# A change to a kernel

A Trainium2 kernel in raw Bass. Each change is traced through the code before it is run; then its result is given, and at the end why.

## The inputs

From the reference program:

~~~python
kernel_name = 'mk_sandwich_d1_jaxref_r8_6d38cf'
~~~

The reference program's inputs, by name, type and shape:

~~~text
L0_attn_x: float32 [4, 1024, 256]
L0_attn_wq: float32 [256, 2048]
L0_attn_wk: float32 [256, 512]
L0_attn_wv: float32 [256, 64]
L0_attn_wo: float32 [256, 256]
L0_ffn_w_up_q: int32 [1024, 256]
L0_ffn_w_up_scale: float32 [1024, 4]
L0_ffn_b_up: float32 [1024]
L0_ffn_w_up_lora_a: float32 [256, 16]
L0_ffn_w_up_lora_b: float32 [16, 1024]
L0_ffn_w_down_q: int32 [256, 1024]
L0_ffn_w_down_scale: float32 [256, 16]
L0_ffn_b_down: float32 [256]
L0_ffn_w_down_lora_a: float32 [1024, 16]
L0_ffn_w_down_lora_b: float32 [16, 256]
~~~

## The kernel

This version passes the check below. Parts that the changes do not touch are left out, as marked.

~~~python
from contextlib import ExitStack
import numpy as np
import concourse.bass as bass
from concourse import mybir
F32 = mybir.dt.float32
F32R = mybir.dt.float32r
F16 = mybir.dt.float16
BF16 = mybir.dt.bfloat16
I32 = mybir.dt.int32
ALU = mybir.AluOpType
ACT = mybir.ActivationFunctionType
AX_X = mybir.AxisListType.X
P = 128
B, S, D = 4, 1024, 256
NH, NG, DQK, DV = 16, 4, 128, 16
REP = NH // NG
WIN, FRONT = 64, 32
HID, RANK = 1024, 16
QBLK = 64
THETA = 10000.0
EPS = 1e-5
CH = 512
NC = B * S // CH
HALVES = S // CH
KC = D // P
HC = HID // P
BLK = CH // WIN
KEYS = 2 * WIN + FRONT
SLOTS = NG * BLK // 2
VP = 3 * (DV + 1)
PSCALE = 2.0 ** 14
MASKED = -1e30
ROPES = NG * (REP + 1)
PER_CHUNK = {"rope": ROPES, "vt": 1, "vw": 1, "vf": 1, "ot": 2, "wo": 2, "xa": 2, "up": 8,
             "down": 4, "xn": 2, "wt": 3, "wu": 4, "wd": 4}
def rope(*tile):
    return ("rope", tile)
NOW, NEXT, LAST, SETUP = 0, 1, -1, "setup"
JOBS = {
# ... lines 40 to 56 left out
ROPE_ORDER = [job[1] for wanted in (NEXT, NOW) for n in range(SLOTS) for label, job in JOBS[n]
              if label == wanted and job[0] == "rope"]
ROPE_AT = {tile: n for n, tile in enumerate(ROPE_ORDER)}
JOBS = {n: [(label, (kind, ROPE_AT[k] if kind == "rope" else k)) for label, (kind, k) in jobs]
        for n, jobs in JOBS.items()}
ON_POOL = [ROPE_AT[tile] for tile in [("q", 2, h) for h in range(REP)] + [("q", 3, 0), ("q", 3, 1)]]
SETUP_JOBS = {4: [("wt", 0), ("wt", 1), ("wt", 2)], 6: [("wu", 0)], 7: [("wu", 1)], 8: [("wu", 2)],
              9: [("wu", 3)], 11: [("wd", 0)], 12: [("wd", 1)], 13: [("wd", 2)], 14: [("wd", 3)]}
PROLOGUE = [job for n in range(SLOTS) for job in JOBS[n] if job[0] == NEXT]
EPILOGUE = [(LAST, (kind, n)) for kind, n in [("ot", 0), ("wo", 0), ("ot", 1), ("wo", 1), ("xa", 0)]
            + [("up", n) for n in range(4)] + [("xa", 1), ("down", 0), ("down", 1)]
            + [("up", n) for n in range(4, 8)] + [("down", 2), ("down", 3)]]
BANKS = 4
LN = 3
FIRST, MIDDLE, FINAL = "first", "middle", "final"
def jobs_of(body, slot):
    found = [j for j in JOBS[slot] if not (body == FIRST and j[0] == LAST)
             and not (body == FINAL and j[0] == NEXT)]
    if body == FIRST:
        found = [(SETUP, j) for j in SETUP_JOBS.get(slot, [])] + found
    return found
def plan_banks(jobs, before):
    n, plan = len(jobs), []
    held = dict(enumerate(before))
    for i, job in enumerate(jobs):
        bank = (i - n) % BANKS
        plan.append((job, bank, held.get(bank)))
        held[bank] = job
    return plan, [held[b] for b in range(BANKS)]
def older(jobs):
    return [(label if label == SETUP else label - 1, job) for label, job in jobs]
def build(nc, x, wq, wk, wv, wo, up_q, up_scale, b_up, up_a, up_b, down_q, down_scale, b_down,
          down_a, down_b, tables, mask01, mask2, ident32, ident16, out):
    ctx = ExitStack()
    with ctx:
        def sb(name, shape, dt=F32):
            return ctx.enter_context(nc.sbuf_tensor(name, shape, dt))
        def sem(name):
            return ctx.enter_context(nc.semaphore(name))
# ... lines 96 to 100 left out
        wdn_hl = [sb(f"wdn_{p}", [P, HC, D], F32R) for p in "hl"]
# ... lines 102 to 110 left out
        xa = sb("xa", [P, 4, D])
# ... lines 112 to 131 left out
        x2_hl = [sb(f"x2_{p}", [P, HC, CH // 2], F32R) for p in "hl"]
        scratch = sb("scratch", [P, 4608])
        zn = scratch[:, 0:1024].rearrange("p (t d) -> p t d", t=4)
        x1 = scratch[:, 1024:2048].rearrange("p (t d) -> p t d", t=4)
        yo = scratch[:, 2048:3072].rearrange("p (t d) -> p t d", t=4)
        x2f = scratch[:, 3072:4096].rearrange("p (b n) -> p b n", b=2)
# ... lines 138 to 156 left out
        ring = [ctx.enter_context(nc.psum_tensor(f"ring{b}", [P, CH], F32)) for b in range(BANKS)]
        ps_s = ctx.enter_context(nc.psum_tensor("ps_s", [P, 2, 512], F32))
        ps_t = ctx.enter_context(nc.psum_tensor("ps_t", [P, 1024], F32))
# ... lines 160 to 183 left out
        shift_done = [sem(f"ln{i}_shift") for i in range(4)]
# ... lines 185 to 187 left out
        x1n_done = sem("x1_normalised")
        x2h_done = sem("hidden_high_done")
        x2l_done = sem("hidden_low_done")
# ... lines 191 to 206 left out
        WSEQ = ["wk", "wq0", "wv", "wq1", "wq2", "wq3", "wo"]
# ... lines 208 to 211 left out
        def count(c, label, kind, n):
            if label == SETUP:
                return n + 1
            per = PER_CHUNK[kind]
            return c * per + (label * per + n + 1)
        def half_of(c, label):
            return (c + label) % HALVES
        def sets(c, n):
            return c * SLOTS + (n + 1)
        def over_chunks(e, body_of):
            body_of(0, FIRST)
            with e.Fori(1, NC - 1) as c:
                body_of(c, MIDDLE)
            body_of(NC - 1, FINAL)
        def planned(body):
            jobs = [j for n in range(SLOTS) for j in jobs_of(body, n)]
            plan, tail = plan_banks(jobs, older(PROLOGUE[-BANKS:]))
            by_slot, at = [], 0
            for n in range(SLOTS):
                k = len(jobs_of(body, n))
                by_slot.append(plan[at:at + k])
                at += k
            return by_slot, tail
# ... lines 235 to 237 left out
        def values_after(n, jobs):
            if n == 1:
                return 1
            work = sum({"ot": 1, "xa": 1, "xn": 1, "down": 6}.get(plan[0][1][0], 3) for plan in jobs[:-1])
            return len(jobs) - 1 if work >= 6 else len(jobs)
        def held(e, q, value):
            e.wait_ge(q, value)
            e.sem_inc(gates[e.engine], 1)
        block = ctx.enter_context(nc.Block())
        @block.sync
        def _(sp):
            def load_x(c, waited):
                if waited:
                    sp.wait_ge(done["xn"], count(c, NOW, "xn", 1))
                    sp.dma_start(xa[:, :, :], x_v[bass.ds(c + 1, 1)].rearrange("a p t d -> p (a t) d")).then_inc(ld_x, 16)
                else:
                    sp.dma_start(xa[:, :, :], x_v[0]).then_inc(ld_x, 16)
            def load_tables(c, label):
                src = tables[bass.ds(half_of(c, label), 1)] if not isinstance(c, int) else \
                    tables[half_of(c, label):half_of(c, label) + 1]
                sp.dma_start(cs[:, :, :], src.rearrange("a p t n -> p (a t) n")).then_inc(ld_cs, 16)
            def load_masks(c, label):
                src = mask01[bass.ds(half_of(c, label), 1)] if not isinstance(c, int) else \
                    mask01[half_of(c, label):half_of(c, label) + 1]
                sp.dma_start(m01[:, :, :], src.rearrange("a p t n -> p (a t) n")).then_inc(ld_m, 16)
            def load_wq(g):
                if g >= 2:
                    sp.wait_ge(w_lo, WSEQ.index(f"wq{g - 2}") + 1)
                sp.dma_start(wq_st[:, g % 2, :, :],
                             wq.rearrange("(k p) n -> p k n", p=P)[:, :, g * 512:(g + 1) * 512]
                             ).then_inc(ld_w[f"wq{g}"], 16)
            def store(c, f):
                sp.wait_ge(x1_free, c * 2 + (f - 2 + 2))
                at = out_v[bass.ds(c - 1, 1), f].rearrange("a p t d -> p (a t) d")
                sp.dma_start(at, yo[:, 2 * f:2 * f + 2, :]).then_inc(stored[f], 16)
            def setup_loads():
# ... lines 274 to 285 left out
                for hh in range(2):
                    sp.dma_start(wo_st[:, hh, :], wo.rearrange("(a hh d) n -> hh a d n", hh=2, d=DV)[hh]
                                 ).then_inc(ld_w["wo"], 16)
                sp.dma_start(bup[:, :], b_up.rearrange("(k p) -> p k", p=P), allow_slow_non_contiguous=True
                             ).then_inc(ld_w["small"], 16)
# ... lines 291 to 297 left out
            def setup_loads_late():
                sp.wait_ge(w_lo, len(WSEQ))
                sp.dma_start(deq.bitcast(I32).rearrange("p (k n) -> p k n", k=HC),
                             up_q.rearrange("(k p) n -> p k n", p=P)).then_inc(ld_w["upq"], 16)
                sp.wait_ge(padded, 1)
                sp.dma_start(upb_st[0:RANK, :], up_b).then_inc(ld_w["rank"], 16)
                sp.dma_start(dnb_st[0:RANK, :], down_b).then_inc(ld_w["rank"], 16)
            def setup_loads_last():
                sp.wait_ge(done["wu"], 4)
                sp.dma_start(deq.bitcast(I32).rearrange("p (k n) -> p k n", k=KC),
                             down_q.rearrange("(k p) n -> p k n", p=P)).then_inc(ld_w["downq"], 16)
# ... lines 309 to 330 left out
            over_chunks(sp, body_of)
            sp.wait_ge(x1_free, NC * 2 - 1)
            sp.dma_start(x1, x_v[NC - 1]).then_inc(ld_x1, 16)
            store(NC, 0)
            store(NC, 1)
            for q in stored:
                sp.wait_ge(q, 16 * (NC + 1))
        @block.tensor
        def _(pe):
            PASSES = ((0, 0), (0, 1), (1, 0))
            def claim(c, before):
                if before is not None:
                    label, (kind, n) = before
                    held(pe, taken[kind], count(c, label, kind, n))
            def scores(c, n, body):
# ... lines 346 to 355 left out
                for bb in range(2):
# ... lines 357 to 360 left out
                    for pr in range(2):
                        mm = pe.matmul(ps_s[:, bb, pr * KEYS:(pr + 1) * KEYS],
                                       qrot[:, g % 2, blk, 2 * pr:2 * pr + 2, :].rearrange("p r q -> p (r q)"),
                                       kwin[:, g, blk, :],
                                       start=False, stop=True, skip_group_check=True)
                mm.then_inc(s_done, 1)
            def transposes(c, m, body):
                pe.wait_ge(exp_done, sets(c, m))
                if body != FIRST or m:
                    pe.wait_ge(pl_done, sets(c, m - 1))
                for k in range(4):
                    pe.transpose(ps_t[:, k * P:(k + 1) * P], prob[:, k, 0:P], id32[:, :])
                pe.wait_ge(pf_done, sets(c, m))
                if body != FIRST or m >= 2:
                    pe.wait_ge(os_done, sets(c, m - 2))
                pe.transpose(ps_t[:, 4 * P:5 * P], pfront[:, :], id32[:, :]).then_inc(t_done, 1)
            def values(c, m, body):
                g, s = divmod(m % SLOTS, NG)
                last = body == FINAL and m == SLOTS - 1
                pe.wait_ge(pl_done, sets(c, m if last else m + 1))
                if last:
                    pe.wait_ge(os_done, sets(c, m - 1))
                if m == 0:
# ... lines 384 to 387 left out
                diag = vdiag[:, 0, g, :]
                pe.matmul(ps_v, ph[:, 4 * P:5 * P], diag, start=True, stop=False,
                          skip_group_check=True)
                pe.matmul(ps_v.rearrange("p (k n) -> p k n", n=VP)[:, :, 0:lo], pl[:, 4 * P:5 * P],
                          diag.rearrange("p (k n) -> p k n", n=VP)[:, :, 0:lo], start=False, stop=False,
                          skip_group_check=True)
                for k in range(4):
                    w = vwin[:, 2 * s + k // 2, g, :]
                    pe.matmul(ps_v[:, k * VP:(k + 1) * VP], ph[:, k * P:(k + 1) * P], w,
                              start=False, stop=False, skip_group_check=True)
                    mm = pe.matmul(ps_v[:, k * VP:k * VP + lo], pl[:, k * P:(k + 1) * P], w[:, 0:lo],
                                   start=False, stop=True, skip_group_check=True)
                mm.then_inc(pv_done, 1)
            def three_passes(to, terms, start=True):
                for i, (a, b) in enumerate(terms):
                    for j, (pa, pb) in enumerate(PASSES):
                        mm = pe.matmul(to, a[pa], b[pb], start=start and i == 0 and j == 0,
                                       stop=i == len(terms) - 1 and j == len(PASSES) - 1)
                return mm
            def job(c, plan):
                (label, (kind, n)), bank, before = plan
                claim(c, before)
                to = ring[bank]
                if kind == "rope":
                    tile = ROPE_ORDER[n]
                    if n == 0:
                        pe.wait_ge(taken["xn"], count(c, label, "xn", KC - 1))
                    if isinstance(c, int) and c + label == 0:
                        name = "wk" if tile[0] == "k" else f"wq{tile[1]}"
                        pe.wait_ge(w_lo, WSEQ.index(name) + 1)
                    if tile[0] == "k":
                        w, at = wk_hl, tile[1] * DQK
                    else:
                        w, at = wq_hl, (tile[1] * REP + tile[2]) * DQK
                    mm = three_passes(to[:, :], [([t[:, k, at:at + DQK] for t in w], [t[:, k, :] for t in xt_hl])
                                                 for k in range(KC)])
                elif kind == "xn":
                    pe.wait_ge(xn_done, c * 1 + (label + 1))
                    if isinstance(c, int) and c < 0:
                        pe.wait_ge(ld_w["ident"], 16)
                    for t in range(4):
                        mm = pe.transpose(to[:, t * P:(t + 1) * P], xa[:, t, n * P:(n + 1) * P], id32[:, :])
                elif kind == "vt":
                    if isinstance(c, int) and c < 0:
# ... lines 432 to 441 left out
                elif kind == "ot":
                    pe.wait_ge(o_done, c * NG + (label + 1) * NG + (n if isinstance(c, int) and c == NC else 0))
                    for b in range(4):
                        mm = pe.transpose(to[:, b * P:(b + 1) * P], oall[:, 4 * n + b, :], id32[:, :])
                elif kind == "wo":
                    pe.wait_ge(taken["ot"], count(c, label, "ot", n))
                    for i in range(2):
                        t = 2 * n + i
                        mm = three_passes(to[:, i * D:(i + 1) * D],
                                          [([o[:, hh, t * P:(t + 1) * P] for o in ot_hl], [w[:, hh, :] for w in wo_hl])
                                           for hh in range(2)])
                elif kind == "xa":
                    pe.wait_ge(x1n_done, c * 2 + (2 * label + n + 1))
                    for k in range(KC):
                        for i in range(2):
                            mm = pe.transpose(to[:, (2 * k + i) * P:(2 * k + i + 1) * P],
                                              zn[:, 2 * n + i, k * P:(k + 1) * P], id32[:, :])
                elif kind == "up":
                    f, h0 = n // 4, 2 * (n % 4)
                    if n % 4 == 0:
                        pe.wait_ge(taken["xa"], count(c, label, "xa", f))
                    for i in range(2):
                        at = (h0 + i) * P
                        mm = three_passes(to[:, i * 256:(i + 1) * 256],
                                          [([w[:, k, at:at + P] for w in wup_hl],
                                            [o[:, k, f * 256:(f + 1) * 256] for o in ot_hl]) for k in range(KC)])
                elif kind == "down":
                    pe.wait_ge(x2l_done, count(c, label, "up", 4 * (n // 2) + 3))
                    i = n % 2
                    mm = three_passes(to[:, 0:D], [([o[:, k, i * P:(i + 1) * P] for o in x2_hl],
                                                    [w[:, k, :] for w in wdn_hl]) for k in range(HC)])
                elif kind == "wt":
                    pe.wait_ge(ld_w["small"], 96)
                    blocks = [upa_st[:, k, :] for k in range(KC)] if n == 0 else \
                        [dna_st[:, 4 * (n - 1) + k, :] for k in range(4)]
                    for i, a in enumerate(blocks):
                        mm = pe.transpose(to[0:RANK, i * P:(i + 1) * P], a, id32[:, :])
                elif kind == "wu":
                    if n == 0:
                        pe.wait_ge(taken["wt"], 3)
                        pe.wait_ge(ld_w["rank"], 32)
                        pe.wait_ge(deq_done, 1)
                    k, hh = n // 2, n % 2
                    pe.matmul(to[:, :], upa_t[:, k * P:(k + 1) * P], upb_st[:, hh * 512:(hh + 1) * 512],
                              start=True, stop=False, skip_group_check=True)
                    for i in range(4):
                        t = deq.rearrange("p (k n) -> p k n", k=HC)[:, 4 * hh + i, k * P:(k + 1) * P]
                        mm = pe.matmul(to[:, i * P:(i + 1) * P], t, id32[:, :], start=False, stop=True,
                                       skip_group_check=True)
                elif kind == "wd":
                    if n == 0:
                        pe.wait_ge(deq_done, 2)
                    for i in range(2):
# ... lines 495 to 497 left out
                        for o in range(KC):
                            t = deq.rearrange("p (k n) -> p k n", k=KC)[:, o, h * P:(h + 1) * P]
                            mm = pe.matmul(to[:, i * D + o * P:i * D + (o + 1) * P], t, id32[:, :],
                                           start=False, stop=True, skip_group_check=True)
                mm.then_inc(done[kind], 1)
            def body_of(c, body):
                slots, _ = planned(body)
                for n in range(SLOTS):
# ... lines 506 to 514 left out
                    for plan in jobs[at:]:
                        job(c, plan)
            for plan in prologue:
                job(-1, plan)
            over_chunks(pe, body_of)
            transposes(NC - 1, SLOTS - 1, FINAL)
            for i, plan in enumerate(epilogue):
                if 1 <= i < 3:
                    values(NC - 1, SLOTS - 3 + i, FINAL)
                job(NC, plan)
        def hi_lo(kind, n, bank):
            to = ring[bank][:, :]
            if kind == "xn":
                return [t[:, n, :] for t in xt_hl], to
            if kind == "xa":
                return [t[:, :, n * 256:(n + 1) * 256] for t in ot_hl], to.rearrange("p (k n) -> p k n", k=KC)
            if kind == "ot":
                return [t[:, :, n * 256:(n + 1) * 256].rearrange("p h (b q) -> p b h q", q=WIN) for t in ot_hl], \
                    to.rearrange("p (b h q) -> p b h q", b=4, h=2)
            if kind == "wu":
                return [t[:, n // 2, (n % 2) * 512:(n % 2 + 1) * 512] for t in wup_hl], to
            return [t[:, 2 * n:2 * n + 2, :] for t in wdn_hl], to.rearrange("p (k n) -> p k n", k=2)
        def value_parts():
            return vrest.rearrange("p (w g d) -> p w g d", g=NG, d=DV), \
                [vwin[:, :, :, i * (DV + 1):i * (DV + 1) + DV] for i in range(3)]
        def rotated_queries(n):
            _, g, h = ROPE_ORDER[n]
            return [qrot[:, g % 2, :, h, :]] + [t[:, n % 2, :].rearrange("p (b n) -> p b n", n=WIN)
                                                for t in (straight, turned)]
        def weight(name):
            if name[:2] == "wv":
                return [(wv_st[:, k, :], [t[:, k, :] for t in wv_hl]) for k in range(KC)]
            if name[:2] == "wo":
                return [(wo_st[:, k, :], [t[:, k, :] for t in wo_hl]) for k in range(2)]
            if name[:2] == "wk":
                src, parts, at = wk_st, wk_hl, 0
            else:
                g = int(name[2])
                src, parts, at = wq_st[:, g % 2, :, :], wq_hl, g * 512
            return [(src[:, k, :].rearrange("p (h f t) -> p h t f", h=4, t=2),
                     [t[:, k, at:at + 512].rearrange("p (h t f) -> p h t f", h=4, t=2) for t in parts])
                    for k in range(KC)]
        @block.scalar
        def _(act):
            def exp(c, n):
                act.wait_ge(max_done, sets(c, n))
                if not (isinstance(c, int) and c == 0 and n == 0):
                    act.wait_ge(t_done, sets(c, n - 1))
                for k in range(4):
                    e = nc.scalar.activation(prob[:, k, :],
                                             ps_s[:, k // 2, (k % 2) * KEYS:(k % 2 + 1) * KEYS],
                                             ACT.Exp, bias=nmax[:, n % 2, k:k + 1])
                e.then_inc(exp_done, 1)
            def prob_high(c, m):
                act.wait_ge(t_done, sets(c, m))
                nc.scalar.activation(p_hl[0][:, m % 2, :], ps_t[:, 0:5 * P], ACT.Copy, scale=PSCALE
                                     ).then_inc(ph_done, 1)
            def split_weight(name):
                i = WSEQ.index(name)
                act.wait_ge(ld_w[name], 32 if name == "wo" else 16)
                for src, parts in weight(name):
                    e = nc.scalar.activation(parts[0], src, ACT.Copy)
                e.then_inc(w_hi, 1)
            def item(c, plan):
                (label, (kind, n)), bank, _ = plan
                ps = ring[bank]
                act.wait_ge(done[kind], count(c, label, kind, n))
                if kind == "rope":
                    if not (isinstance(c, int) and c + label == 0 and n < 2):
                        act.wait_ge(rot_done, count(c, label, kind, n - 2))
                    nc.scalar.activation(turned[0:64, n % 2, :], ps[64:128, :], ACT.Copy)
                    nc.scalar.activation(turned[64:128, n % 2, :], ps[0:64, :], ACT.Copy).then_inc(swapped, 1)
                elif kind == "vt":
                    if isinstance(c, int) and c < 0:
                        act.wait_ge(zeroed, 1)
                    else:
                        nc.scalar.activation(vt[:, 0:WIN], vt[:, CH:CH + WIN], ACT.Copy).then_inc(v_carry, 1)
                        act.wait_ge(v_carry, c + (label + 0))
                    nc.scalar.activation(vtf[:, :].rearrange("p (k n) -> p k n", k=4),
                                         ps[0:64, 0:FRONT].unsqueeze(1).broadcast_to([64, 4, FRONT]), ACT.Copy)
                    nc.scalar.activation(vt[:, WIN:], ps[0:64, :], ACT.Copy).then_inc(taken["vt"], 1)
                elif kind == "vw":
                    nc.scalar.activation(vwin[:, :, :, 0:DV], ps[:, :].rearrange("p (w g d) -> p w g d", g=NG, d=DV),
                                         ACT.Copy).then_inc(high["vw"], 1)
                elif kind == "vf":
                    nc.scalar.activation(vfp[:, 0, :], ps[:, 0:64], ACT.Copy).then_inc(high["vf"], 1)
                elif kind == "wo":
                    act.wait_ge(shift_done[1], count(c, label, "wo", n))
                    for i in range(2):
                        e = normalise(1, zn[:, 2 * n + i, :], ps[:, i * D:(i + 1) * D], 2 * n + i)
                    e.then_inc(taken["wo"], 1)
                elif kind == "up":
                    if n >= 2:
                        act.wait_ge(x2l_done, count(c, label, kind, n - 2))
                    for i in range(2):
                        h = 2 * (n % 4) + i
                        e = nc.scalar.activation(x2f[:, n % 2, i * 256:(i + 1) * 256], ps[:, i * 256:(i + 1) * 256],
                                                 ACT.Relu, bias=bup[:, h:h + 1])
                    e.then_inc(taken["up"], 1)
                elif kind == "wt":
                    act.wait_ge(padded, 1)
                    if n == 0:
                        nc.scalar.activation(upa_t[0:RANK, :], ps[0:RANK, 0:256], ACT.Copy).then_inc(taken["wt"], 1)
                    else:
                        nc.scalar.activation(dna_t[0:RANK, (n - 1) * 512:n * 512], ps[0:RANK, :], ACT.Copy
                                             ).then_inc(taken["wt"], 1)
                else:
                    parts, src = hi_lo(kind, n, bank)
                    nc.scalar.activation(parts[0], src, ACT.Copy).then_inc(high[kind], 1)
            def normalise(i, to, src, t):
                return nc.scalar.activation(to, src, ACT.Identity, bias=nmr[:, i, t:t + 1], scale=rstd[:, i, t:t + 1])
            def normalise_x1(c):
                for f in range(2):
                    act.wait_ge(shift_done[2], c * 2 + (2 * LAST + f + 1))
                    for t in (2 * f, 2 * f + 1):
                        e = normalise(2, zn[:, t, :], x1[:, t, :], t)
                    e.then_inc(x1n_done, 1)
            def normalise_y(c, label, n):
                act.wait_ge(shift_done[3], c * 2 + (2 * label + n + 1))
                for i in range(2):
                    t = 2 * n + i
                    e = normalise(3, yo[:, t, :], yo[:, t, :], t)
                e.then_inc(y_norm, 1)
            def body_of(c, body):
                slots, _ = planned(body)
                for n in range(SLOTS):
                    if body != FIRST or n:
                        prob_high(c, n - 1)
                    exp(c, n)
                    if n:
                        for (label, (kind, k)), _, _ in slots[n - 1]:
                            if kind == "down" and k % 2:
                                normalise_y(c, label, k // 2)
                    for plan in sorted(slots[n], key=lambda plan: plan[0][1] == ("wo", 1)):
                        if plan[0][1][0] != "down":
                            item(c, plan)
                    if body == FIRST and n in after_slot:
                        split_weight(after_slot[n])
                    if n == 6 and body != FIRST:
                        normalise_x1(c)
            for plan, name in zip(prologue, before_job):
                if name:
                    split_weight(name)
                item(-1, plan)
            act.wait_ge(ld_w["small"], 96)
            over_chunks(act, body_of)
            prob_high(NC - 1, SLOTS - 1)
            for plan in epilogue:
                kind, n = plan[0][1]
                if kind != "down":
                    item(NC, plan)
                    if (kind, n) == ("wo", 1):
                        normalise_x1(NC)
                elif n % 2:
                    normalise_y(NC, LAST, n // 2)
        @block.vector
        def _(dve):
            V = nc.vector
            def maxima(c, n):
                dve.wait_ge(s_done, sets(c, n))
                V.tensor_reduce(nmax[:, n % 2, :].rearrange("p (b r) -> p b r", b=2),
                                ps_s[:, :, 0:2 * KEYS].rearrange("p b (r k) -> p b r k", r=2),
                                AX_X, ALU.max, negate=True).then_inc(max_done, 1)
            def prob_low(c, m):
                dve.wait_ge(ph_done, sets(c, m))
                V.scalar_tensor_tensor(p_hl[1][:, m % 2, :], ps_t[:, 0:5 * P], PSCALE, p_hl[0][:, m % 2, :],
                                       ALU.mult, ALU.subtract).then_inc(pl_done, 1)
            def sum_parts(c, m, body):
                m = m % SLOTS if m >= 0 else m
                g, s = divmod(m % SLOTS, NG)
                dve.wait_ge(pv_done, sets(c, m))
                if s == 0 and not (body == FIRST and m == 0):
                    dve.wait_ge(o_done, c * NG + (m // NG))
                V.tensor_reduce(osum[:, s, :, :], ps_v.rearrange("p (k a n) -> p k n a", k=4, a=3),
                                AX_X, ALU.add).then_inc(os_done, 1)
            def normalise_heads(c, m, body):
                m = m % SLOTS if m >= 0 else m
                g, s = divmod(m % SLOTS, NG)
                by_halves = body == FINAL and m // NG == NG - 1
                if s < NG - 1 and not (by_halves and s == 1):
                    return
                dve.wait_ge(os_done, sets(c, m))
                s0 = NG // 2 if by_halves and s == NG - 1 else 0
                outs, blocks = slice(4 * s0, 4 * s + 4), slice(2 * s0, 2 * s + 2)
                some = osum[:, :, :, :].rearrange("p s k n -> p (s k) n")[:, outs, :]
                V.reciprocal(rsum[:, outs].unsqueeze(2), some[:, :, DV:DV + 1]).then_inc(r_done, 1)
                dve.wait_ge(r_done, c * NG + (m // NG + 1 + (s0 > 0)))
                if g == 0 and body != FIRST:
                    dve.wait_ge(done["ot"], count(c, LAST, "ot", 1))
                V.tensor_tensor(oall[:, blocks, g * 32:(g + 1) * 32].rearrange("p b (r d) -> p b r d", r=2),
                                some[:, :, 0:DV].rearrange("p (b r) d -> p b r d", r=2),
                                rsum[:, outs].rearrange("p (b r) -> p b r", r=2).unsqueeze(3).broadcast_to(
                                    [P, 2 * (s - s0 + 1), 2, DV]),
                                ALU.mult).then_inc(o_done, 1)
            def ln_stats(i, srcs, t0, before):
                q, n = ln_step[i], len(srcs)
                for t, src in enumerate(srcs):
                    e = V.bn_stats(st[:, i, t0 + t, :], src)
                e.then_inc(q, 1)
                held(dve, q, before + 1)
                for t in range(n):
                    e = V.bn_aggr(mv[:, i, t0 + t, :], st[:, i, t0 + t, :])
                e.then_inc(q, 1)
                dve.wait_ge(q, before + 2)
                V.tensor_scalar(minus_mean[:, i, t0:t0 + n].unsqueeze(2), mv[:, i, t0:t0 + n, 0:1], -1.0, None,
                                ALU.mult)
                V.tensor_scalar(vareps[:, i, t0:t0 + n].unsqueeze(2), mv[:, i, t0:t0 + n, 1:2], EPS, None,
                                ALU.add).then_inc(q, 1)
            def stats_x(c, label):
                dve.wait_ge(ld_x, c * 16 + 16 * (label + 1))
                ln_stats(0, [xa[:, t, :] for t in range(4)], 0, c * LN + LN * label)
            def normalise_x(c, label):
                dve.wait_ge(rstd_done[0], c + (label + 1))
                for t in range(4):
                    e = V.tensor_scalar(xa[:, t, :], xa[:, t, :], mv[:, 0, t, 0:1], rstd[:, 0, t:t + 1],
                                        ALU.subtract, ALU.mult)
                e.then_inc(xn_done, 1)
            def stats_x1(c, f):
                dve.wait_ge(x1_done, c * 2 + (2 * LAST + f + 1))
                ln_stats(2, [x1[:, 2 * f + i, :] for i in range(2)], 2 * f, c * (2 * LN) + (2 * LAST + f) * LN)
            def split_weight(name):
                i = WSEQ.index(name)
                dve.wait_ge(w_hi, i + 1)
                for src, parts in weight(name):
                    e = V.tensor_tensor(parts[1], src, parts[0], ALU.subtract)
                e.then_inc(w_lo, 1)
            def dequant(n):
                q, w = (up_q, down_q)[n], deq.bitcast(I32)
                dve.wait_ge(ld_w[("upq", "downq")[n]], 16)
                dve.wait_ge(ld_w["small"], 96)
                tiles, sc = ((HC, scu), (KC, scd))[n]
                wide = 2048 // tiles
                for k in range(tiles):
                    v = w[:, k * wide:(k + 1) * wide].rearrange("p (b n) -> p b n", n=QBLK)
                    o = deq[:, k * wide:(k + 1) * wide].rearrange("p (b n) -> p b n", n=QBLK)
                    e = V.scalar_tensor_tensor(o, v, -7.5, sc[:, k, :].unsqueeze(2).broadcast_to([P, wide // QBLK, QBLK]),
                                               ALU.add, ALU.mult)
                e.then_inc(deq_done, 1)
            def cosines(c, label, n, bank):
                dve.wait_ge(swapped, count(c, label, "rope", n))
                if n == 0:
                    dve.wait_ge(ld_cs, c * 16 + 16 * (label + 1))
                if not (isinstance(c, int) and c + label == 0 and n < 2):
                    dve.wait_ge(rot_done, count(c, label, "rope", n - 2))
                V.tensor_tensor(straight[:, n % 2, :], ring[bank][:, :], cs[:, 0, :], ALU.mult
                                ).then_inc(taken["rope"], 1)
# ... lines 761 to 798 left out
            def item(c, plan):
                (label, (kind, n)), bank, _ = plan
                ps = ring[bank]
                if kind == "rope":
                    cosines(c, label, n, bank)
                elif kind in ("xn", "ot", "xa", "wu", "wd"):
                    dve.wait_ge(high[kind], count(c, label, kind, n))
                    parts, src = hi_lo(kind, n, bank)
                    V.tensor_tensor(parts[1], src, parts[0], ALU.subtract).then_inc(taken[kind], 1)
                elif kind == "vw":
                    dve.wait_ge(high["vw"], count(c, label, kind, n))
                    if not (isinstance(c, int) and c == 0):
                        dve.wait_ge(v_wide, c * 2)
                    else:
                        dve.wait_ge(zeroed, 1)
                    rest, part = value_parts()
                    V.tensor_tensor(rest, ps[:, :].rearrange("p (w g d) -> p w g d", g=NG, d=DV), part[0],
                                    ALU.subtract).then_inc(taken["vw"], 1)
                elif kind == "vf":
                    dve.wait_ge(high["vf"], count(c, label, kind, n))
                    V.tensor_tensor(vfrest[:, :], ps[:, 0:64], vfp[:, 0, :], ALU.subtract).then_inc(taken["vf"], 1)
                elif kind == "wo":
                    dve.wait_ge(done["wo"], count(c, label, kind, n))
                    ln_stats(1, [ps[:, i * D:(i + 1) * D] for i in range(2)], 2 * n, count(c, label, kind, n - 1) * LN)
                elif kind == "up":
                    dve.wait_ge(taken["up"], count(c, label, kind, n))
                    V.tensor_copy(x2_hl[0][:, 2 * (n % 4):2 * (n % 4) + 2, :],
                                  x2f[:, n % 2, :].rearrange("p (k n) -> p k n", k=2)).then_inc(x2h_done, 1)
                elif kind == "down":
                    dve.wait_ge(done["down"], count(c, label, kind, n))
                    f, i = divmod(n, 2)
                    if i == 0:
                        dve.wait_ge(stored[f], c * 16 + (16 * label + 16))
                    V.tensor_tensor(yo[:, n, :], ps[:, 0:D], bdn[:, :], ALU.add).then_inc(taken["down"], 1)
                    if i == 1:
                        dve.wait_ge(taken["down"], count(c, label, kind, n))
                        ln_stats(3, [yo[:, 2 * f + i, :] for i in range(2)], 2 * f, c * (2 * LN) + (2 * label + f) * LN)
            def front_values(c):
                b = c * 5
                dve.wait_ge(taken["vf"], count(c, NOW, "vf", 0))
                V.tensor_copy(vfp[:, 1, :], vfrest[:, :]).then_inc(v_step, 1)
                dve.wait_ge(v_step, b + 1)
                V.tensor_tensor(vfp[:, 2, :], vfrest[:, :], vfp[:, 1, :], ALU.subtract).then_inc(v_step, 1)
                dve.wait_ge(v_step, b + 2)
                half = half_of(c, NOW)
                for t in range(4):
                    rows = slice(32 * t, 32 * t + 32)
                    if isinstance(c, int):
                        to = vdiag[rows, half, :, t * VP:(t + 1) * VP]
                    else:
# ... lines 849 to 853 left out
            def flush(c, keep=0):
                while len(waiting) > keep:
                    label, n = waiting.pop(0)
                    if n not in ON_POOL:
                        rotate(c, label, n)
            def items(c, plans, keep=1):
                for plan in plans:
                    label, (kind, n) = plan[0]
                    if kind == "rope":
                        flush(c, keep)
                        waiting.append((label, n))
                    item(c, plan)
# ... lines 866 to 910 left out
                e = V.memset(vdiag[32 * t:32 * t + 32, :, :, t * VP + DV:t * VP + DV + 1], 1.0)
            e.then_inc(zeroed, 1)
            stats_x(-1, NEXT)
            normalise_x(-1, NEXT)
            for plan, name in zip(prologue, before_job):
                if name:
                    split_weight(name)
                items(-1, [plan], keep=0)
            over_chunks(dve, body_of)
            normalise_heads(NC - 1, SLOTS - 3, FINAL)
            prob_low(NC - 1, SLOTS - 1)
            for i, plan in enumerate(epilogue):
                item(NC, plan)
                if i < 2:
                    sum_parts(NC - 1, SLOTS - 2 + i, FINAL)
                if i == 1:
                    normalise_heads(NC - 1, SLOTS - 1, FINAL)
                if plan[0][1] == ("wo", 1):
                    stats_x1(NC, 0)
                    stats_x1(NC, 1)
        @block.gpsimd
        def _(pool):
            G = nc.gpsimd
            def item(c, plan):
                label, (kind, n) = plan[0]
                if kind == "rope":
                    pool.wait_ge(swapped, count(c, label, "rope", n))
                    if n == 0:
                        pool.wait_ge(ld_cs, c * 16 + 16 * (label + 1))
                    G.tensor_tensor(turned[:, n % 2, :], turned[:, n % 2, :], cs[:, 1, :], ALU.mult
                                    ).then_inc(sin_done, 1)
                elif kind == "up":
                    pool.wait_ge(x2h_done, count(c, label, kind, n))
                    k = 2 * (n % 4)
                    G.tensor_tensor(x2_hl[1][:, k:k + 2, :], x2f[:, n % 2, :].rearrange("p (k n) -> p k n", k=2),
                                    x2_hl[0][:, k:k + 2, :], ALU.subtract).then_inc(x2l_done, 1)
                elif kind == "down" and n % 2:
                    power(3, n - 1, 2, c * 2 + (2 * label + n // 2))
                elif kind == "wo":
                    power(1, 2 * n, 2, count(c, label, kind, n - 1))
            def residual(c, plan):
                label, (kind, n) = plan[0]
                if n == 0:
                    pool.wait_ge(ld_x1, c * 16 + 16 * (label + 1))
                pool.wait_ge(taken["wo"], count(c, label, kind, n))
                G.tensor_tensor(x1[:, 2 * n:2 * n + 2, :], x1[:, 2 * n:2 * n + 2, :], zn[:, 2 * n:2 * n + 2, :],
                                ALU.add).then_inc(x1_done, 1)
            def power(i, t0, n, before):
                pool.wait_ge(ln_step[i], before * LN + LN)
                G.tensor_tensor(rstd[:, i, t0:t0 + n], vareps[:, i, t0:t0 + n], minus_half[:, 0:n], ALU.pow
                                ).then_inc(rstd_done[i], 1)
                pool.wait_ge(rstd_done[i], before + 1)
                G.tensor_tensor(nmr[:, i, t0:t0 + n], minus_mean[:, i, t0:t0 + n], rstd[:, i, t0:t0 + n], ALU.mult
                                ).then_inc(shift_done[i], 1)
            def power_x(c, label):
                power(0, 0, 4, c + label)
            def power_x1(c, f):
                power(2, 2 * f, 2, c * 2 + (2 * LAST + f))
            def gather_front(c, n):
                pool.wait_ge(exp_done, sets(c, n))
                if not (isinstance(c, int) and c == 0 and n == 0):
                    pool.wait_ge(t_done, sets(c, n - 1))
                pool.sem_inc(gates[pool.engine], 1)
                G.tensor_copy(pfront[:, :].rearrange("p (k n) -> p k n", k=4), prob[:, :, P:KEYS]
                              ).then_inc(pf_done, 1)
            def rotate(c, label, n):
                g = ROPE_ORDER[n][1]
                pool.wait_ge(sin_done, count(c, label, "rope", n))
                pool.wait_ge(taken["rope"], count(c, label, "rope", n))
                pool.wait_ge(rot_done, count(c, label, "rope", n - 1))
                if g >= 2 or not (isinstance(c, int) and c + label == 0):
                    pool.wait_ge(s_done, c * SLOTS + (label * SLOTS + NG * g - NG))
                G.tensor_tensor(*rotated_queries(n), ALU.add).then_inc(rot_done, 1)
            def window_values(c):
                rest, part = value_parts()
                held(pool, taken["vw"], count(c, NOW, "vw", 0))
                G.tensor_copy(part[1], rest).then_inc(v_wide, 1)
                pool.wait_ge(v_wide, c * 2 + 1)
                G.tensor_tensor(part[2], rest, part[1], ALU.subtract).then_inc(v_wide, 1)
            def finish(c, label, n):
                pool.wait_ge(y_norm, c * 2 + (2 * label + n + 1))
                G.tensor_tensor(yo[:, 2 * n:2 * n + 2, :], yo[:, 2 * n:2 * n + 2, :], x1[:, 2 * n:2 * n + 2, :],
                                ALU.add).then_inc(x1_free, 1)
            def body_of(c, body):
                slots, _ = planned(body)
                for n in range(SLOTS):
# ... lines 997 to 1003 left out
                    if body == FIRST and n == 3:
                        pool.wait_ge(w_lo, len(WSEQ))
                        pool.wait_ge(v_wide, 2)
                        G.memset(scratch[:, 2048:4608], 0.0).then_inc(padded, 1)
                    if n:
                        for (label, (kind, k)), _, _ in slots[n - 1]:
                            if kind == "down" and k % 2:
                                finish(c, label, k // 2)
                    if n == 8 and body != FINAL:
                        power_x(c, NEXT)
                    if n == 6 and body != FIRST:
                        power_x1(c, 1)
                    for plan in slots[n]:
                        item(c, plan)
                    if n == 5 and body != FIRST:
                        power_x1(c, 0)
                    for plan in slots[n]:
                        if plan[0][1][0] == "wo":
                            residual(c, plan)
            pool.wait_ge(zeroed, 1)
            power_x(-1, NEXT)
            for plan in prologue:
                item(-1, plan)
            over_chunks(pool, body_of)
            for plan in epilogue:
                item(NC, plan)
                kind, n = plan[0][1]
                if kind == "wo":
                    residual(NC, plan)
                    if n == 1:
                        power_x1(NC, 0)
                        power_x1(NC, 1)
                if kind == "down" and n % 2:
                    finish(NC, LAST, n // 2)
def constants():
    freq = (1.0 / THETA ** (np.arange(0, DQK, 2)[:DQK // 2].astype(np.float32) / DQK)).astype(np.float32)
    ang = np.outer(np.arange(S, dtype=np.float32), freq).T
    scale = np.float32(float(DQK) ** -0.25)
    cos, sin = np.cos(ang) * scale, np.sin(ang) * scale
    tables = np.stack([np.concatenate([cos, cos]), np.concatenate([-sin, sin])], 1)
    tables = tables.reshape(P, 2, HALVES, CH).transpose(2, 0, 1, 3)
    q = np.arange(P) % WIN
    half_masks = []
    for blk in range(3):
        row = WIN * blk + q[:, None]
        band_keys = WIN * (blk - 1) + np.arange(2 * WIN)[None, :]
        band = (band_keys >= 0) & (band_keys <= row) & (band_keys > row - WIN)
        front_keys = np.arange(FRONT)[None, :]
        front = front_keys <= row - WIN
        ok = np.concatenate([band, front], 1)
        half_masks.append(np.tile(np.where(ok, 0.0, MASKED), (1, 2)))
    mask01 = np.stack([np.stack([half_masks[0], half_masks[1]], 1), np.stack([half_masks[2]] * 2, 1)])
    return (np.ascontiguousarray(tables, dtype=np.float32), mask01, half_masks[2], np.eye(P))
_INS = ["L0_attn_x", "L0_attn_wq", "L0_attn_wk", "L0_attn_wv", "L0_attn_wo", "L0_ffn_w_up_q",
        "L0_ffn_w_up_scale", "L0_ffn_b_up", "L0_ffn_w_up_lora_a", "L0_ffn_w_up_lora_b", "L0_ffn_w_down_q",
        "L0_ffn_w_down_scale", "L0_ffn_b_down", "L0_ffn_w_down_lora_a", "L0_ffn_w_down_lora_b"]
def kernel(**inputs):
# ... lines 1061 to 1068 left out
    args = [nc.dram_tensor(f"in_{k}", a.shape, mybir.dt.from_np(a.dtype), kind="ExternalInput").ap()
            for k, a in arrays.items()]
    out = nc.dram_tensor("out", (B, S, D), F32, kind="ExternalOutput").ap()
# ... lines 1072 to 1075 left out
~~~

## The check

Each version is built for the chip and then run in the instruction-level simulator with its race detector on. The run must end, and the outputs must be finite and agree with the reference within bounds. A version can fail by a data race, a semaphore race, a deadlock, NaN or inf, wrong values, a read of memory that it has not written, or a refusal by the build. The simulator fills memory that was never written with NaN and refuses most reads of bytes that still belong to an earlier tile. The race detector takes semaphore waits and drains, with what follows from them, as order. Queue order serves between TensorE's matmuls and transposes, except in the row-tile case below; on another engine it does not order a compute instruction's write after an earlier compute instruction's read, whatever the distance. It also counts as data races, when nothing orders them, two engines on one PSUM bank and 32-partition quadrant, reads included; two matmuls from different row tiles of one tiling mode into one bank and quadrant; and two Pool instructions in which different Q7 cores both read or both write the same 16 partitions, the cores being counted from each operand's start partition. A wait on an engine's compute instruction covers its earlier compute instructions. Most reads of SBUF or PSUM bytes last written under another tensor's name are refused, padding included.

## Change 1, to the kernel above

~~~diff
--- before.py
+++ after.py
@@ -398,11 +398,11 @@
                     mm = pe.matmul(ps_v[:, k * VP:k * VP + lo], pl[:, k * P:(k + 1) * P], w[:, 0:lo],
                                    start=False, stop=True, skip_group_check=True)
                 mm.then_inc(pv_done, 1)
-            def three_passes(to, terms, start=True):
+            def three_passes(to, terms, first=True, last=True):
                 for i, (a, b) in enumerate(terms):
                     for j, (pa, pb) in enumerate(PASSES):
-                        mm = pe.matmul(to, a[pa], b[pb], start=start and i == 0 and j == 0,
-                                       stop=i == len(terms) - 1 and j == len(PASSES) - 1)
+                        mm = pe.matmul(to, a[pa], b[pb], start=first and i == 0 and j == 0,
+                                       stop=last and i == len(terms) - 1 and j == len(PASSES) - 1)
                 return mm
             def job(c, plan):
                 (label, (kind, n)), bank, before = plan
@@ -466,10 +466,13 @@
                                           [([w[:, k, at:at + P] for w in wup_hl],
                                             [o[:, k, f * 256:(f + 1) * 256] for o in ot_hl]) for k in range(KC)])
                 elif kind == "down":
-                    pe.wait_ge(x2l_done, count(c, label, "up", 4 * (n // 2) + 3))
-                    i = n % 2
-                    mm = three_passes(to[:, 0:D], [([o[:, k, i * P:(i + 1) * P] for o in x2_hl],
-                                                    [w[:, k, :] for w in wdn_hl]) for k in range(HC)])
+                    f, i = divmod(n, 2)
+                    for k in range(0, HC, 2):
+                        if i == 0:
+                            pe.wait_ge(x2l_done, count(c, label, "up", 4 * f + k // 2))
+                        mm = three_passes(to[:, 0:D], [([o[:, j, i * P:(i + 1) * P] for o in x2_hl],
+                                                        [w[:, j, :] for w in wdn_hl]) for j in (k, k + 1)],
+                                          first=k == 0, last=k == HC - 2)
                 elif kind == "wt":
                     pe.wait_ge(ld_w["small"], 96)
                     blocks = [upa_st[:, k, :] for k in range(KC)] if n == 0 else \
@@ -537,6 +540,9 @@
         def value_parts():
             return vrest.rearrange("p (w g d) -> p w g d", g=NG, d=DV), \
                 [vwin[:, :, :, i * (DV + 1):i * (DV + 1) + DV] for i in range(3)]
+        def hidden_parts(n):
+            k = 2 * (n % 4)
+            return [t[:, k:k + 2, :] for t in x2_hl], x2f[:, n % 2, :].rearrange("p (k n) -> p k n", k=2)
         def rotated_queries(n):
             _, g, h = ROPE_ORDER[n]
             return [qrot[:, g % 2, :, h, :]] + [t[:, n % 2, :].rearrange("p (b n) -> p b n", n=WIN)
@@ -623,12 +629,11 @@
                     nc.scalar.activation(parts[0], src, ACT.Copy).then_inc(high[kind], 1)
             def normalise(i, to, src, t):
                 return nc.scalar.activation(to, src, ACT.Identity, bias=nmr[:, i, t:t + 1], scale=rstd[:, i, t:t + 1])
-            def normalise_x1(c):
-                for f in range(2):
-                    act.wait_ge(shift_done[2], c * 2 + (2 * LAST + f + 1))
-                    for t in (2 * f, 2 * f + 1):
-                        e = normalise(2, zn[:, t, :], x1[:, t, :], t)
-                    e.then_inc(x1n_done, 1)
+            def normalise_x1(c, f):
+                act.wait_ge(shift_done[2], c * 2 + (2 * LAST + f + 1))
+                for t in (2 * f, 2 * f + 1):
+                    e = normalise(2, zn[:, t, :], x1[:, t, :], t)
+                e.then_inc(x1n_done, 1)
             def normalise_y(c, label, n):
                 act.wait_ge(shift_done[3], c * 2 + (2 * label + n + 1))
                 for i in range(2):
@@ -651,7 +656,8 @@
                     if body == FIRST and n in after_slot:
                         split_weight(after_slot[n])
                     if n == 6 and body != FIRST:
-                        normalise_x1(c)
+                        normalise_x1(c, 0)
+                        normalise_x1(c, 1)
             for plan, name in zip(prologue, before_job):
                 if name:
                     split_weight(name)
@@ -661,12 +667,14 @@
             prob_high(NC - 1, SLOTS - 1)
             for plan in epilogue:
                 kind, n = plan[0][1]
+                if (kind, n) == ("wo", 1):
+                    normalise_x1(NC, 0)
                 if kind != "down":
                     item(NC, plan)
-                    if (kind, n) == ("wo", 1):
-                        normalise_x1(NC)
-                elif n % 2:
-                    normalise_y(NC, LAST, n // 2)
+                if (kind, n) == ("xa", 0):
+                    normalise_x1(NC, 1)
+                if (kind, n) in (("up", 7), ("down", 3)):
+                    normalise_y(NC, LAST, n // 4)
         @block.vector
         def _(dve):
             V = nc.vector
@@ -729,6 +737,11 @@
                     e = V.tensor_scalar(xa[:, t, :], xa[:, t, :], mv[:, 0, t, 0:1], rstd[:, 0, t:t + 1],
                                         ALU.subtract, ALU.mult)
                 e.then_inc(xn_done, 1)
+            def hidden_low(c, label, job):
+                n = job[1]
+                dve.wait_ge(x2h_done, count(c, label, "up", n))
+                parts, src = hidden_parts(n)
+                V.tensor_tensor(parts[1], src, parts[0], ALU.subtract).then_inc(x2l_done, 1)
             def stats_x1(c, f):
                 dve.wait_ge(x1_done, c * 2 + (2 * LAST + f + 1))
                 ln_stats(2, [x1[:, 2 * f + i, :] for i in range(2)], 2 * f, c * (2 * LN) + (2 * LAST + f) * LN)
@@ -822,8 +835,8 @@
                     ln_stats(1, [ps[:, i * D:(i + 1) * D] for i in range(2)], 2 * n, count(c, label, kind, n - 1) * LN)
                 elif kind == "up":
                     dve.wait_ge(taken["up"], count(c, label, kind, n))
-                    V.tensor_copy(x2_hl[0][:, 2 * (n % 4):2 * (n % 4) + 2, :],
-                                  x2f[:, n % 2, :].rearrange("p (k n) -> p k n", k=2)).then_inc(x2h_done, 1)
+                    parts, src = hidden_parts(n)
+                    V.tensor_copy(parts[0], src).then_inc(x2h_done, 1)
                 elif kind == "down":
                     dve.wait_ge(done["down"], count(c, label, kind, n))
                     f, i = divmod(n, 2)
@@ -920,14 +933,17 @@
             normalise_heads(NC - 1, SLOTS - 3, FINAL)
             prob_low(NC - 1, SLOTS - 1)
             for i, plan in enumerate(epilogue):
+                if plan[0][1] == ("wo", 1):
+                    stats_x1(NC, 0)
                 item(NC, plan)
+                if plan[0][1][0] == "up":
+                    hidden_low(NC, *plan[0])
+                if plan[0][1] == ("xa", 0):
+                    stats_x1(NC, 1)
                 if i < 2:
                     sum_parts(NC - 1, SLOTS - 2 + i, FINAL)
                 if i == 1:
                     normalise_heads(NC - 1, SLOTS - 1, FINAL)
-                if plan[0][1] == ("wo", 1):
-                    stats_x1(NC, 0)
-                    stats_x1(NC, 1)
         @block.gpsimd
         def _(pool):
             G = nc.gpsimd
@@ -941,9 +957,8 @@
                                     ).then_inc(sin_done, 1)
                 elif kind == "up":
                     pool.wait_ge(x2h_done, count(c, label, kind, n))
-                    k = 2 * (n % 4)
-                    G.tensor_tensor(x2_hl[1][:, k:k + 2, :], x2f[:, n % 2, :].rearrange("p (k n) -> p k n", k=2),
-                                    x2_hl[0][:, k:k + 2, :], ALU.subtract).then_inc(x2l_done, 1)
+                    parts, src = hidden_parts(n)
+                    G.tensor_tensor(parts[1], src, parts[0], ALU.subtract).then_inc(x2l_done, 1)
                 elif kind == "down" and n % 2:
                     power(3, n - 1, 2, c * 2 + (2 * label + n // 2))
                 elif kind == "wo":
@@ -1026,13 +1041,12 @@
                 item(-1, plan)
             over_chunks(pool, body_of)
             for plan in epilogue:
-                item(NC, plan)
                 kind, n = plan[0][1]
+                if kind != "up":
+                    item(NC, plan)
                 if kind == "wo":
                     residual(NC, plan)
-                    if n == 1:
-                        power_x1(NC, 0)
-                        power_x1(NC, 1)
+                    power_x1(NC, n)
                 if kind == "down" and n % 2:
                     finish(NC, LAST, n // 2)
 def constants():
~~~

### Trace

1. Hunks in order.
 - `three_passes`: `start` becomes `first`, and a new `last` gates `stop`.
 - PE "down": one wait on `x2l_done` becomes four waits for i == 0 and none for i == 1; k runs in pairs.
 - `hidden_parts(n)`: names slices of x2_hl and x2f.
 - Scalar: `normalise_x1(c, f)` is split by f; the body calls both; the epilogue places f=0 before item ("wo",1) and f=1 after ("xa",0); `normalise_y` goes after ("up",7) and ("down",3).
 - Vector: new `hidden_low`; "up" uses hidden_parts; epilogue `stats_x1` moves, and hidden_low follows each up.
 - Pool: "up" uses hidden_parts; the epilogue skips "up"; `power_x1(NC, n)` follows each residual.

2. Epilogue order: ot0, wo0, ot1, wo1, xa0, up0-3, xa1, down0, down1, up4-7, down2, down3. PE issues in this order and is not edited there.

3. PE down counts. `count(c,label,"up",4f+k//2)` with per 8 gives, in the epilogue (c=4, label=-1), 32-8+4f+k/2+1, so 25..28 for f=0 and 29..32 for f=1. x2l_done rises once per up. k pair (0,1) is written by up 4f, since `k = 2 * (n % 4)`. So each wait covers its two slices, provided increments run in order on one engine. For n odd there are no waits, but n-1 ran earlier on PE with the full count, and PE waits are in order. Does every body issue down n-1 before down n? ROPE_ORDER aside, JOBS is partly left out, but the epilogue list and values order by n; the old code's LN and `i == 0` tests also presume it.

4. Accumulation group. first only at k==0, i==0, j==0; last at k==6. start at pass 0 clears bits in the bank; later matmuls add. Total 8*3=24 matmuls, the same as before. `mm` is the last one and `then_inc(done)` follows. A semaphore wait between matmuls of an open group touches nothing in PSUM; ring[bank] is claimed by `claim` beforehand. Other callers of three_passes pass two arguments (to, terms) with no `start=`: rope, wo, up. The vt, vw and vf jobs lie in omitted lines; the diff leaves them unaltered, so a `start=` there cannot be ruled out from the printed lines, and the verdict does not rest on it.

5. x2l_done semaphore: Pool increments in the loop, DVE in the epilogue. Is a wait satisfiable by different increments? Last Pool increment is up 7 of label -1 in chunk NC-1, value 8*3=24. The first DVE increment makes 25. Does DVE's increment come only after Pool's 24th? DVE hidden_low(up0) waits x2h_done>=25, set by DVE's own tensor_copy, which waits taken["up"]>=25, from ACT item up0, which waits done["up"]>=25 on PE. PE up0 follows all earlier downs on PE; down 2 of chunk 3 in the final body waits x2l_done>=24. PE passed it, so Pool's 24 increments completed before. Ordered, on every schedule.

6. Waits on x2l_done around the handover. ACT "up" n>=2 waits count n-2: epilogue up2 waits 25, which DVE provides. For n<2 no wait: ACT up0 overwrites x2f[:,0], read by Pool up6 of the previous chunk (value 23). ACT waits done["up"] 25, from PE after down 2 waited 24, so ordered. up4 waits 27, written by hidden_low(up2), which is the last reader of x2f[:,0]. The tensor_copy reader up2 on DVE precedes it; a wait on an engine's compute instruction covers its earlier compute instructions. Closed.

7. x2_hl write hazards. up4's tensor_copy overwrites x2_h[0:2], read by PE down0/down1 (f=0). DVE up4 waits taken up 29, from ACT after done["up"] 29 from PE up4, which PE issues after down1. A wait on PE's up4 covers its earlier matmuls. hidden_low likewise follows. In the loop bodies the same chain holds, Pool via x2h_done. New question: since down waits piecewise, could a down start while writers remain? Down reads only slices waited for. Loop body: down 0 could now issue earlier with respect to slice 3 only, which it waits for at k=6. Closed.

8. hidden_low operands: x2f fp32, x2_hl[0] F32R, output F32R, all SBUF at partition 0, `[P,2,256]` each: the shape the Pool op had. `*plan[0]` is (label, job), and `n = job[1]`. DVE split code already writes F32R parts by tensor_tensor. RAW: x2h_done waited. Names: `hidden_parts` is defined in build scope before block functions run; legal.

9. DVE stats in the epilogue. `stats_x1(NC,0)` now sits before item wo1. It waits x1_done >= 4*2-2+1=7, from Pool residual wo0, which waits taken["wo"] count(4,-1,"wo",0)=7, from ACT item wo0, which waits shift_done[1] >= 7, from Pool power(1), which waits ln_step[1] from DVE item wo0. DVE order: ot0, wo0, ot1, stats_x1(0), wo1. Pool: item wo0 (power 1), residual wo0, power_x1(NC,0), item ot1 (none), item wo1, residual, power_x1(NC,1). ACT: ot0, wo0, ot1, normalise_x1(0), wo1, xa0, normalise_x1(1). PE: values at i=1 and 2 precede wo0 and ot1.

10. Deadlock walk. ACT normalise_x1(0) waits shift_done[2] >= 7, from power_x1(NC,0) on Pool, which needs ln_step[2] 6*... = `before*LN+LN`, before = 8-2=6, so 21, from stats_x1(0), which depends on wo0 only. DVE stats_x1(0) waits Pool residual wo0, which needs ACT wo0, already before. DVE ot1 needs high["ot"] from ACT ot1, before normalise. sum_parts at i=0,1 and normalise_heads at i==1 come after wo0 and before ot1 on DVE, as before. But `o_done` for ot1 on PE waits NG+1 extra, given by normalise_heads at i=1; unchanged. Then DVE wo1 waits done["wo"], from PE wo1, which waits taken["ot"] and claims. ring claims: wo1 is job 3 of the epilogue; its bank held a job of the final body; xa0 claims ot0, up0 claims wo0, and so on. xa0 on PE waits x1n_done 7 = normalise_x1(0). It reads zn[0:2]. Fine.

11. ACT xa0 waits PE xa0, then high; DVE item xa0 then stats_x1(1), which waits x1_done 8, from Pool residual wo1, from ACT wo1 (before xa0). DVE wo1's `ln_stats` precedes. ACT normalise_x1(1) waits shift_done[2] 8, from power_x1(NC,1), which waits ln_step[2] 24, from stats_x1(1) on DVE after item xa0. DVE xa0 needs ACT high xa0, issued before. No cycle. PE xa1 waits x1n_done 8; PE up0-3 come first and need taken["xa"]. ACT up0 follows normalise_x1(1). Closed.

12. Hazard on zn: normalise_x1(0) writes zn[0:2]; Pool residual wo0 read zn[0:2] (Pool done before power_x1(0): the wait on shift_done covers earlier Pool reads). ACT wo1 writes zn[2:4], previously read by PE xa1 of chunk 3; PE wo1 done covers. normalise_x1(1) writes zn[2:4] after shift_done 8, covering residual wo1. x1: Pool residual wo1 writes x1[2:4] while ACT reads x1[0:2]; disjoint. The store/`ld_x1` load happens earlier through x1_free.

13. Shared statistic tiles. power_x1(0) writes rstd[:,2,0:2]; disjoint index i=2 and t. The ln step counter: ln_stats(2,…,before=18) waits 19,20 as `held`, single incrementer DVE, in order. ln_step[1] of wo1 is separate. Pool's `power` waits own rstd_done, total unchanged. minus_half is read only.

14. normalise_y after ("up",7): `n//4` gives 7//4=1 and for ("down",3) 3//4=0. So the first call is normalise_y(NC,LAST,1), waiting shift_done[3] >= 8-2+1+1=8, before ("down",3) calls n=0 waiting 7. Checking the arithmetic: 7//4 = 1, 3//4 = 0. Previously `n // 2` at down1 gave 0 and at down3 gave 1. Is shift_done[3] 8 reachable while ACT sits after up7? It comes from Pool power(3) at down3, needing DVE down3, needing PE down3. PE down2 waits x2l_done 32 from DVE hidden_low(up7), which needs ACT up7 (issued before). PE down3 claims a bank last held by a job 4 back: up6→down2? order …up5, up6, up7, down2, down3: down3 claims up5, taken by ACT earlier. DVE down2 waits stored[1] 64 = 4*16-16+16, from SP store(c=3, f=1), earlier. So DVE and Pool reach shift 8 without ACT.

15. Pool, in order: down1: item power(3), then `finish(NC, LAST, 0)`, which waits y_norm >= 8-2+0+1=7. This blocks Pool until ACT's first epilogue y_norm increment. ACT performs that only after shift_done[3] >= 8, which Pool gives at item down3, behind finish 0. Pool order in the epilogue: …xa1, down0, down1 (power, finish 0), up skipped, down2, down3 (power). So Pool waits for y_norm 7 at finish 0; ACT waits for shift_done[3] 8 at normalise_y(1). Shift_done[3] stands at 7 after Pool's down1 power. Each waits on the other.

16. Checking that y_norm is not already 7: normalise_y runs once per f per chunk; loop bodies do label LAST for chunks 0..2, giving 6 by the end of the final body. The count formula c*2+2*label+n+1 with c=4 equals 7 for the first epilogue call, so 6 stand. Shift_done[3] likewise is 7 after power at down1 (before=4*2-2+0=6, then +1). Nothing else increments either semaphore, since power(3,…) appears only under "down".

17. The stall does not depend on timing: ACT issues in order and `n // 4` is fixed. The remaining engines drain to their own waits, and SP `store(NC,0)` waits x1_free, never met. The step-14 statement that Pool reaches shift 8 without ACT is thereby corrected.

18. Weighing: the piecewise down waits, the x2l_done handover, and the zn reuse all close. The `n // 4` index swaps the order of the two y normalisations, and Pool's `finish(NC, LAST, 0)` sits before the power that ACT demands. The forecast is a certain deadlock between ACT and Pool at the end of the epilogue, met with no earlier race found in the printed lines.

Verdict before the run: it deadlocks (chance of passing: 4 in 100).

### Result

The version deadlocked.

~~~text
DeadlockException: Deadlock detected!
simulate(): machine quiescent with 13 timeline(s) still parked — deadlock:
  Core 0: PL waits for ACT, ACT waits for PL.
  The program has branches, so an instruction said to be still to come may never run.
  Core 0: PL is stuck at I-6350 (TensorTensor, kernel.py:1007): network_normalised (Sem169) is 14 and must be >= 15. ACT I-4161 (Activation, kernel.py:631) would add 1, but comes 1 instruction after I-4160, where ACT is stuck; 1 more instruction would add to it.
  Core 0: ACT is stuck at I-4160 (Activation, kernel.py:631): ln3_shift (Sem162) is 15 and must be >= 16. PL I-6354 (TensorTe
~~~

## Trying a fix

Step 15 found this cycle. With NC 8 instead of the trace's 4, Pool's `finish(NC, LAST, 0)` needs network_normalised (`y_norm`) 15 and sees 14; ACT's `normalise_y` with `n // 4` equal to 1 after up 7 needs ln3_shift 16 and sees 15. Half 0 must come first.

~~~diff
--- before.py
+++ after.py
@@ -675,5 +675,5 @@
                     normalise_x1(NC, 1)
                 if (kind, n) in (("up", 7), ("down", 3)):
-                    normalise_y(NC, LAST, n // 4)
+                    normalise_y(NC, LAST, int(kind == "down"))
         @block.vector
         def _(dve):
~~~

After up 7 ACT now asks for half 0, whose shift count 15 Pool gives at down 1 before it blocks in `finish`. That raises `y_norm` to 15, Pool reaches down 3 and gives 16, and half 1 follows. No count or buffer changes. Pool is no longer needed for the epilogue's up jobs, so its wait behind up 7 closes no cycle. The remaining risk is a race in the late epilogue that the deadlock hid. Chance of passing: 90 in 100.

The patched version passed the check.

The run confirms that half 0 after up 7 and half 1 after down 3 end the wait cycle, and that no race hid behind the deadlock under this check; it was not run on a chip. The patch cures the fault: it corrects one index, adds no wait and gives up no part of the change. The split waits of the "down" jobs and the subtraction moved to VectorE passed together with it; no run tested either alone.

## Why change 1 failed

In-order queues decide the case: an engine stopped at a wait cannot give a count that its own later instruction would give. Before the change, ScalarE called `normalise_y(NC, LAST, n // 2)` at down 1 and down 3, so the halves came in the order in which Pool runs `power` and `finish`; the patch restores that order at the new places. A chip would hang too: the Trainium skill's page on debugging hangs names unsatisfiable semaphore waits as a cause (not run).

The trace in hindsight. The forecast was right, by the real cause: step 15 decided it, and step 16's argument that nothing else raises either count supports it.

The chunk count is false throughout: "c=4" should be NC = 8.
- Step 3: "25..28" is 57..60, "29..32" is 61..64.
- Step 5: "24" is 56, "25" is 57, "chunk 3" is 7. Step 6: "23" is 55, "24" is 56, "25" is 57, "27" is 59. Step 7: "29" is 61; "slice 3 only" is false, since down 0 may also start before ups 1 and 2 are done, and waits for them at k = 2 and 4.
- Step 9: "7" is 15. Step 13: "before=18" is 42, "19,20" are 43 and 44, and only the first of these two waits goes through `held`.
- Step 10: "7" is 15, "6" is 14, "21" is 45; "NG+1 extra" is 1. `sum_parts` for i=0 precedes wo0, not "after wo0".
- Step 11: "8" is 16, "24" is 48; step 12: "shift_done 8" is 16, "chunk 3" is 7.
- Step 14: "8" is 16, "7" is 15, "32" is 64, "64" is 128, "c=3" is 7; "reach shift 8 without ACT" is false, as step 17 says.
- Steps 15 to 17: "8" is 16, "7" is 15, "6" is 14, "chunks 0..2" is 0..6.

Step 4 left a `start=` in the omitted jobs open; the build accepted them, and the patched version passed with them.

To carry over. When a call is moved to fire after different jobs, evaluate its index expression for each job in the new condition, then follow the order of halves through every engine that waits on the other's count.
